# A change to a kernel

A Trainium2 kernel in Tile. Each change is traced through the code before it is run; then its result is given, and at the end why.

## The kernel

This version passes the check below. Parts that the changes do not touch are left out, as marked.

~~~python
from contextlib import ExitStack
from itertools import chain
import concourse.bass as bass
import concourse.tile as tile
from concourse import mybir
from concourse.bass import ds, ts
from concourse.masks import make_identity
from concourse._compat import with_exitstack
FP = mybir.dt.float32
BF = mybir.dt.bfloat16
F16 = mybir.dt.float16
I32 = mybir.dt.int32
U8 = mybir.dt.uint8
AF = mybir.ActivationFunctionType
ALU = mybir.AluOpType
AX = mybir.AxisListType
ET = mybir.EngineType
PSUM = bass.MemoryType.PSUM
DRAM = bass.MemoryType.DRAM
P = 128
D = 128
DE = 64
H = 8
EPS = 1e-5
SLOPE = 0.2
SUPER = 8
WIN = 42
QUAD = 4
UNIT = (2, 3, 4)
RING = 70
RROWS = 16
UNIT_TILES = 14
LANES = 8
QBLOCKS = 10
TABS = 3
OUT = 128
STR = 5
DIG = 10
PIECE = 100
ROW = 2 * D + 1
MARK = 2048.0
MAGIC = float(3 << 22)
NGRP = 4
AHEAD_GRP = 6
NB = 4
FIRST = 1
BEHIND = 3
AHEAD = 115
LEAD = 4
SURE = 3.75
CHUNKS = ((95, 7), (73, 7), (68, 6), (57, 5), (46, 4), (37, 3), (27, 3))
BECAUSE = "worked out within these bounds on the chip"
def _ceil(a, b):
    return -(-a // b)
def interleave(*jobs):
    jobs = [[g, max(n, 1), 0] for g, n in jobs]
    while jobs:
        job = min(jobs, key=lambda j: (j[2] + 0.5) / j[1])
        try:
            next(job[0])
            job[2] += 1
        except StopIteration:
            jobs.remove(job)
def some_steps(job, n):
    for _ in range(n):
        next(job, None)
        yield
class Later:
    def __init__(self):
        self.now = 0
        self.todo = {}
    def after(self, steps, job):
        self.todo.setdefault(self.now + steps, []).append(job)
    def step(self):
        self.now += 1
        for job in self.todo.pop(self.now, []):
            job()
    def rest(self):
        while self.todo:
            self.step()
            yield
@with_exitstack
def kernel_body(ctx: ExitStack, tc: tile.TileContext, n_edges, x, src, dst, ea, w_nv, w_qt, w_kt,
                    w_et, a1, a2, rows, cols, b2, out):
    nc = tc.nc
    NP = x.shape[0]
    NTN = NP // P
    NT = src.shape[1]
    NG = NT // SUPER
    NBIN = DIG * DIG
    assert NTN <= NBIN <= OUT and 2 * 5 * DIG <= NBIN and NG <= 512 and NP >= WIN
    chunks = []
    g0 = 0
    whole = sum(n for n, _ in CHUNKS)
    for i, (n, _) in enumerate(CHUNKS):
        n = NG - g0 if i == len(CHUNKS) - 1 else max(1, round(NG * n / whole))
        chunks.append((g0, n))
        g0 += n
    NC = len(chunks)
    means = [(min((g0 + n) * SUPER * P, n_edges) - g0 * SUPER * P) / NTN for g0, n in chunks]
    tiles_of = []
    for c in reversed(range(NC)):
        mean = sum(means[c:])
        needed = mean + SURE * mean ** 0.5 - P * sum(tiles_of)
        tiles_of.insert(0, max(_ceil(int(needed) + 1, P), CHUNKS[c][1]))
    chunks = [(g0, n, t, NTN * t) for (g0, n), t in zip(chunks, tiles_of)]
    unit_of = [max(u for u in UNIT if u == UNIT[0] or u * t <= UNIT_TILES) for t in tiles_of]
    units_in = [_ceil(NTN, u) for u in unit_of]
    sizes = [max(t for _, _, _, t in chunks[c::TABS]) * P for c in range(TABS)]
    assert all(chunks[c][3] * P == sizes[c] for c in range(TABS)) and all(u in UNIT for u in unit_of)
    base_of = [sum(sizes[:c % TABS]) for c in range(NC)]
    most_cols = max(n for _, n, _, _ in chunks) * SUPER
    spare = sum(sizes)
    assert all((n * SUPER) % (8 * STR) in (0, *range(LANES, 8 * STR)) for _, n, _, _ in chunks)
    from_slot = []
    carried = 0
    for c in range(TABS):
        mean = means[c] + carried
        carried = max(0, mean - tiles_of[c] * P)
        from_slot.append(min(tiles_of[c] * P, 8 * int((mean - SURE * mean ** 0.5) / 8)))
        assert 0 <= tiles_of[c] * P - from_slot[c] <= 2 * P
    room = [from_slot[c] if c < TABS else tiles_of[c] * P for c in range(NC)]
    most_tiles = max(u * t for u, t in zip(unit_of, tiles_of))
    NU = max(units_in)
    def quads_of(ct, nb):
        apart = [(s * ct + a, s * ct + min(a + QUAD, ct)) for s in range(nb) for a in range(0, ct, QUAD)]
        whole = [(a, min(a + QUAD, nb * ct)) for a in range(0, nb * ct, QUAD)]
        return apart if len(apart) == len(whole) else whole
    units = []
    start = 0
    for c, (_, _, ct, _) in enumerate(chunks):
# ... lines 132 to 137 left out
        for u in range(units_in[c]):
            nb = min(un, NTN - u * un)
            units.append({"c": c, "u": u, "b": u * un, "nb": nb, "ct": ct, "n": nb * ct, "quads": quads_of(ct, nb),
                          "nq": nq, "lag": lag, "start": start})
            start += nq
    first_unit = [sum(units_in[:c]) for c in range(NC)]
    const = ctx.enter_context(tc.tile_pool(name="const", bufs=1))
    keep = ctx.enter_context(tc.tile_pool(name="keep", bufs=1))
    dram = ctx.enter_context(tc.tile_pool(name="dram", bufs=1, space=DRAM))
    hn_tab = dram.tile([NP, D], FP, name="hn_tab")
    q_tab = dram.tile([NP, 3 * D], BF, name="q_tab")
    kv_tab = dram.tile([NP, 6 * D], BF, name="kv_tab")
    off_d = dram.tile([NT, P], U8, name="off_d")
    pl_d = dram.tile([4 * most_tiles, P], U8, name="pl_d")
    qrow_d = dram.tile([P, NT], I32, name="qrow_d")
    flag_d = dram.tile([P, NT], FP, name="flag_d")
    tab = dram.tile([spare + 8 * STR * P, ROW], FP, name="tab")
    late = ctx.enter_context(tc.tile_pool(name="late", bufs=1))
# ... lines 156 to 159 left out
    def wait_for(ins, other, reason):
        tc.add_manual_dep(ins, other.name, mybir.DependencyInfo(mybir.DependencyClass.Sync, mybir.DependencyReason.DATA),
                          reason=reason)
    def clear_ends(c):
        size = chunks[c][2] * P
        k = size - from_slot[c]
        for b in range(NTN if k > 0 else 0):
            at = base_of[c] + (b + 1) * size
            i = nc.sync.dma_start(out=tab[at - k:at, :].rearrange("(p j) r -> p (j r)", j=2), in_=blank[0:k // 2, :])
            for other in chain(*sent[:c]):
                tc.declare_no_dep(i.ins, other, reason="edges of the chunks before take no slot that is zeroed")
            ends_of[c].append(i.ins)
            yield
    ident = const.tile([P, P], FP, name="ident")
    make_identity(nc, ident)
    ident_b = const.tile([P, P], BF, name="ident_b")
    nc.vector.tensor_copy(ident_b, ident)
    minus_b = const.tile([P, P], BF, name="minus_b")
    nc.vector.tensor_scalar(minus_b, ident, -1.0, None, op0=ALU.mult)
    ones = const.tile([P, P], FP, name="ones")
    nc.vector.memset(ones, 1.0)
    scratch = ExitStack()
    once = scratch.enter_context(tc.tile_pool(name="once", bufs=1))
    first = once.tile([P, P], FP, name="first")
    nc.gpsimd.memset(first, 1.0)
    nc.gpsimd.affine_select(out=first, in_=first, compare_op=ALU.is_gt, fill=0.0, base=0,
                            pattern=[[1, P]], channel_multiplier=-1)
    nc.vector.scalar_tensor_tensor(first, ident, MARK, first, op0=ALU.mult, op1=ALU.add)
    first_b = const.tile([P, P], F16, name="first_b")
    nc.vector.tensor_copy(first_b, first)
    rest_b = const.tile([P, P], F16, name="rest_b")
    nc.vector.tensor_sub(rest_b, ones, first)
    def iota(name, n, base, step, mult, kind=FP, p=P, pattern=None):
        i = once.tile([p, n], I32, name=name + "_i")
        nc.gpsimd.iota(i, pattern=pattern or [[step, n]], base=base, channel_multiplier=mult)
        f = const.tile([p, n], kind, name=name)
        nc.vector.tensor_copy(f, i)
        return f
    slot_of = [iota(f"slot_of{c}", ct, 0, 1, ct) for c, (_, _, ct, _) in enumerate(chunks)]
    filled = [late.tile([P, NTN], FP, name=f"filled{c}") for c in range(3)]
    carry = [late.tile([P, NTN], FP, name=f"carry{c}") for c in range(2)]
    hole = late.tile([P, 8], FP, name="hole")
    hole_i = late.tile([P, 8], I32, name="hole_i")
    zeros = late.tile([P, ROW], FP, name="zeros")
    nc.vector.memset(zeros, 0.0)
    shift_of = [late.tile([P, 1], FP, name=f"shift_of{c}") for c in range(2)]
    iota_f = iota("iota_f", P, 1, 1, 0)
    bins_f = iota("bins_f", NBIN, 0, 1, 0)
    bins_b = const.tile([P, NBIN, STR], BF, name="bins_b")
    nc.vector.tensor_copy(bins_b, bins_f.unsqueeze(2).to_broadcast([P, NBIN, STR]))
    edge_f = iota("edge_f", 8 * STR, 0, P, 1)
    part1 = iota("part1", 1, 1, 0, 1)
    row_f = iota("row_f", 1, 0, 0, 1, p=STR * DIG)
    tens_f = iota("tens_f", DIG, 0, STR, 0, p=STR * DIG)
    rows_in = const.tile([STR * DIG, DIG], FP, name="rows_in")
    nc.vector.tensor_scalar(tens_f, tens_f, row_f, None, op0=ALU.subtract)
    nc.vector.tensor_scalar(rows_in, tens_f, 0.0, None, op0=ALU.is_le)
    nc.vector.scalar_tensor_tensor(rows_in, tens_f, -float(STR), rows_in, op0=ALU.is_gt, op1=ALU.mult)
    same = const.tile([STR * DIG, STR], FP, name="same")
    first_row = once.tile([STR * DIG, 1], FP, name="first_row")
# ... lines 220 to 222 left out
    third = const.tile([P, 1], FP, name="third")
# ... lines 224 to 228 left out
    a2_sb = const.tile([P, 32], FP, name="a2_sb")
    nc.vector.memset(a2_sb, 0.0)
    nc.scalar.dma_start(out=a2_sb[:, :H], in_=a2)
    b2_col = const.tile([P, 1], FP, name="b2_col")
# ... lines 233 to 236 left out
    w_ea = const.tile([P, 2, D], FP, name="w_ea")
    pools = [ctx.enter_context(tc.tile_pool(name="count", bufs=2)), ctx.enter_context(tc.tile_pool(name="plan", bufs=1)),
             ctx.enter_context(tc.tile_pool(name="ps_c", bufs=1, space=PSUM))]
    beside = []
    def pools_of(c):
        return beside if c == 1 else pools
    ps_t = ctx.enter_context(tc.tile_pool(name="ps_t", bufs=1, space=PSUM))
    t_bank = ps_t.tile([P, 512], FP, name="t_bank")
    with tc.tile_pool(name="bias_row", bufs=1) as bp:
        b2_row = bp.tile([1, 4, 32], FP, name="b2_row")
# ... lines 247 to 254 left out
    beta3 = const.tile([3, D], BF, name="beta3")
# ... lines 256 to 258 left out
    place1 = keep.tile([P, NT], U8, name="place1")
    block = keep.tile([P, NT], U8, name="block")
    base_i = keep.tile([1, NG], I32, name="base_i")
    trips = keep.tile([1, NC + 1], I32, name="trips")
    left = keep.tile([P, 1], FP, name="left")
    nc.vector.memset(left, 0.0)
    t_end = n_edges // P
    live = keep.tile([P, NT - t_end + 1], FP, name="live")
    slots = {}
    bounds = {}
    def index(c):
        g0, n, _, _ = chunks[c]
        t0, m = g0 * SUPER, n * SUPER
        raw_src, raw_dst = (xp.tile([P, most_cols], I32, name=name)[:, :m] for name in ("raw_src", "raw_dst"))
# ... lines 273 to 275 left out
        whole, f, offset = (xp.tile([P, most_cols + STR], FP, name=name)[:, :m] for name in ("whole", "f", "offset"))
# ... lines 277 to 284 left out
        head = xp.tile([1, NG], FP, name="head")
# ... lines 286 to 293 left out
        nc.vector.scalar_tensor_tensor(raw_src, f, float(P), whole, op0=ALU.mult, op1=ALU.add)
        inside = xp.tile([P, most_cols + STR], FP, name="whole")[:, :m]
# ... lines 296 to 298 left out
        nc.vector.scalar_tensor_tensor(inside, offset, float(WIN), inside, op0=ALU.is_lt, op1=ALU.mult)
# ... lines 300 to 309 left out
        for k, at in enumerate(range(0, m, QUAD * P)):
# ... lines 311 to 315 left out
            off_t = xp.tile([P, QUAD, P], U8, name=f"off_t{k % 2}")
# ... lines 317 to 325 left out
    def index_steps(c):
        return 12 + 2 * _ceil(chunks[c][1] * SUPER, QUAD * P)
    def whole_run():
        if t_end < NT:
            e_i = xp.tile([P, NT - t_end], I32, name="e_i")
            nc.gpsimd.iota(e_i, pattern=[[P, NT - t_end]], base=t_end * P, channel_multiplier=1)
            nc.vector.tensor_scalar(live[:, :NT - t_end], e_i, float(n_edges), None, op0=ALU.is_lt)
        bound_i = xp.tile([1, NG], I32, name="bound_i")
        nc.gpsimd.iota(bound_i, pattern=[[AHEAD, NG]], base=FIRST * NB * P - BEHIND * AHEAD - WIN, channel_multiplier=0)
        bounds["all"] = xp.tile([1, NG], FP, name="bound")
        nc.vector.tensor_scalar(bounds["all"], bound_i, float(NP - WIN), None, op0=ALU.min)
# ... lines 337 to 339 left out
    def count(c):
        g0, n, _, _ = chunks[c]
        cp, ip, ps_c = pools_of(c)
        hist = ps_c.tile([P, 512], FP, name="run")
# ... lines 344 to 348 left out
        for p0 in range(first_tile, last_tile, piece):
            w = min(piece, last_tile - p0)
            deep = ip.tile([P, piece], FP, name="f" if c == 0 else "deep")
            nc.vector.tensor_scalar(deep[:, :w], block[:, p0:p0 + w], 0.5, 1.0 / DIG, op0=ALU.add, op1=ALU.mult)
            nc.vector.tensor_scalar(deep[:, :w], deep[:, :w], -0.5, None, op0=ALU.add)
            nc.vector.tensor_scalar(deep[:, :w], deep[:, :w], MAGIC, None, op0=ALU.add)
            hi = cp.tile([P, piece], BF, name="hi")
# ... lines 356 to 358 left out
            lo = ip.tile([P, piece], BF, name="lo")
            if w % STR:
                nc.vector.memset(lo[:, w:], -1.0)
            nc.vector.scalar_tensor_tensor(lo[:, :w], hi[:, :w], -float(DIG), block[:, p0:p0 + w],
                                           op0=ALU.mult, op1=ALU.add)
            for t0 in range(0, w, wide):
                groups = _ceil(min(wide, w - t0), STR)
                if c == 0:
                    both = [xp.tile([P, wide * DIG], F16, name=f"one{i}_{t0 // wide % 2}") for i in range(2)]
                else:
                    one = cp.tile([P, NBIN, STR], F16, name="one").rearrange("p a b -> p (a b)")
                    both = [one[:, i * wide * DIG:(i + 1) * wide * DIG] for i in range(2)]
                two = []
                for v, o in zip((hi, lo), both):
                    o = o.rearrange("p (g b k) -> p g b k", b=DIG, k=STR)
                    nc.vector.tensor_tensor(
                        o[:, :groups], v[:, t0:t0 + groups * STR].rearrange("p (g k) -> p g k", k=STR).unsqueeze(2)
                        .to_broadcast([P, groups, DIG, STR]),
                        bins_b[:, :DIG, :].unsqueeze(1).to_broadcast([P, groups, DIG, STR]), op=ALU.is_equal)
                    two.append(o)
                yield
                for g in range(groups):
# ... lines 381 to 384 left out
        below[c] = so = pools_of(c)[1].tile([STR * DIG, STR + 1, DIG], FP, name="below")
        nc.vector.memset(so[:, 0, :], 0.0)
        nc.vector.tensor_mul(so[:, 1:, :], hist[:STR * DIG, :STR * DIG].rearrange("p (k b) -> p k b", k=STR),
                             same.unsqueeze(2).to_broadcast([STR * DIG, STR, DIG]))
        for k in range(2, STR + 1):
            nc.vector.tensor_add(so[:, k, :], so[:, k, :], so[:, k - 1, :])
        yield
    def over_rows(a):
        return rows_in[:, a:a + 1].to_broadcast([STR * DIG, P])
    def plan(c):
        ct = chunks[c][2]
        _, ip, ps_c = pools_of(c)
        bank = ps_c.tile([P, 512], FP, name="run")
# ... lines 398 to 401 left out
        least = ip.tile([P, 2], FP, name="least")
        here = filled[c % 3]
        if c == 0:
            nc.vector.tensor_reduce(least[:, 1:2], bank[:, 0:NTN], AX.X, ALU.max)
        else:
            nc.vector.tensor_add(here, bank[:, 0:NTN], carry[(c - 1) % 2])
            nc.vector.tensor_reduce(least[:, 1:2], here, AX.X, ALU.max)
        nc.vector.tensor_scalar(least[:, 1:2], least[:, 1:2], MARK, 1e6, op0=ALU.is_ge, op1=ALU.mult)
        nc.vector.tensor_scalar(here, bank[:, 0:NTN] if c == 0 else here, least[:, 1:2], None, op0=ALU.subtract)
        nc.vector.tensor_scalar(shift_of[c % 2], least[:, 1:2], base_of[c] - MARK, None, op0=ALU.add)
        if c < NC - 1:
            nc.vector.tensor_scalar(carry[c % 2], here, -float(ct * P), 0.0, op0=ALU.add, op1=ALU.max)
            nc.vector.tensor_scalar(carry[c % 2], carry[c % 2], float(room[c + 1]), None, op0=ALU.min)
        if c < TABS:
            nc.vector.tensor_reduce(least[:, 0:1], here, AX.X, ALU.min)
            nc.vector.tensor_scalar(trips[:, c:c + 1], least[0:1, 0:1], float(from_slot[c]), None, op0=ALU.is_lt)
        yield
    def clear_holes(c):
        ct = chunks[c][2]
        some = values(trips[0:1, c:c + 1], ET.Pool, 1)[0]
        for arm in tc.Switch({ET.Pool: some}, 2):
            for b in range(NTN if arm == 1 else 0):
                nc.gpsimd.tensor_scalar(hole[:, 0:ct], slot_of[c], filled[c % 3][:, b:b + 1], float(base_of[c] + b * ct * P - spare),
                                        op0=ALU.is_ge, op1=ALU.mult)
                nc.gpsimd.tensor_tensor(hole[:, 0:ct], hole[:, 0:ct], slot_of[c], op=ALU.add)
                nc.gpsimd.tensor_scalar(hole_i[:, 0:ct], hole[:, 0:ct], float(spare), None, op0=ALU.add)
                for j in range(ct):
                    i = nc.gpsimd.indirect_dma_start(
                        out=tab[:, :], out_offset=bass.IndirectOffsetOnAxis(ap=hole_i[:, j:j + 1], axis=0),
                        in_=zeros, in_offset=None)
                    for other in chain(sent[c - 1] if c else (), sent[c], sent[c + 1]):
                        tc.declare_no_dep(i.ins, other, reason="what is zeroed is no edge's slot")
                    holes_of[c].append(i.ins)
    def values(row, engine, high):
        return nc.values_load_multi_w_load_instructions(
            row, engines=[engine], min_val=0, max_val=high, skip_runtime_bounds_check_because=BECAUSE)[1]
    def place_slots(c):
        g0, n, ct, tiles = chunks[c]
# ... lines 440 to 442 left out
        slots[c] = [late.tile([P, batch], I32, name=f"slots{c % 2}_{k}") for k in range(_ceil(nt, batch))]
        flags = {}
        first_none = max(0, t_end - g0 * SUPER)
        run = ps_c.tile([P, 512], FP, name="run")
# ... lines 447 to 450 left out
        if c > 0:
            nc.vector.tensor_add(strips[:, :NTN, :], strips[:, :NTN, :],
                                 carry[(c - 1) % 2].unsqueeze(2).to_broadcast([P, NTN, STR]))
        ones_of = {}
        def select(t0):
            m = min(STR, nt - t0)
            one = cp.tile([P, NBIN, STR], F16, name="one")
            nc.vector.tensor_tensor(
                one[:, :, :m], bins_b[:, :, :m],
                block[:, g0 * SUPER + t0:g0 * SUPER + t0 + m].unsqueeze(1).to_broadcast([P, NBIN, m]), op=ALU.is_equal)
            ones_of[t0] = one[:, :, :m]
        def add(t0, matrix):
            o = ones_of[t0]
            nc.tensor.matmul(strips[:, :, :o.shape[2]], lhsT=matrix, rhs=o, start=False, stop=False, skip_group_check=True)
        to_put = []
        def put_flags():
            for t0, t1, rank in to_put:
                nc.sync.dma_start(out=flag_d[:, g0 * SUPER + t0:g0 * SUPER + t1], in_=rank[:, :t1 - t0])
            to_put.clear()
        def settle(t0, t1):
# ... lines 471 to 475 left out
            rank = cp.tile([P, 8 * STR], FP, name="rank")
            most = base_of[c] + ct * P
            nc.vector.tensor_scalar(rank[:, :m], num, float(most + (room[c + 1] if c < NC - 1 else 0)), None, op0=ALU.is_ge)
            nc.vector.scalar_tensor_tensor(rank[:, :m], blk, float(OUT), rank[:, :m], op0=ALU.is_ge, op1=ALU.max)
            to = cp.tile([P, 8 * STR], FP, name="to")
            if c < NC - 1:
                nxt = chunks[c + 1][2] * P
                far = cp.tile([P, 8 * STR], FP, name="far")
                nc.vector.tensor_scalar(far[:, :m], num, float(most), None, op0=ALU.is_ge)
                nc.vector.tensor_scalar(to[:, :m], blk, float(nxt - ct * P), float(base_of[c + 1] - most), op0=ALU.mult, op1=ALU.add)
                nc.vector.tensor_mul(far[:, :m], far[:, :m], to[:, :m])
# ... lines 487 to 496 left out
            some = cp.tile([P, 1], FP, name="some")
# ... lines 498 to 501 left out
        for t0 in range(0, nt, STR):
# ... lines 503 to 508 left out
            if t0 == done:
                flags[t0] = cp.tile([P, batch], FP, name="num")
# ... lines 511 to 518 left out
    def ready(c):
        yield from count(c)
        yield from plan(c)
        yield from place_slots(c)
    def ready_steps(c):
        nt = chunks[c][1] * SUPER
        return _ceil(nt, (8 if c == 0 else 5) * STR) + 4 + 2 * _ceil(nt, STR)
    def ready_planned():
        return _ceil(chunks[0][1] * SUPER, 8 * STR) + 3
    def ready_enough():
        return ready_steps(0) - 2 * _ceil(chunks[0][1] * SUPER, STR) + 2 * 8 + 1
    def nodes():
        xts, hns, partss, parts2s, tpos, hTs, means, sqs, rs, mp = {}, {}, {}, {}, {}, {}, {}, {}, {}, {}
        size = {b: min(NB, NTN - b * NB) for b in range(_ceil(NTN, NB))}
        def load(b):
            n = size[b]
            xts[b] = np_.tile([P, NB, D], FP, name="xt")
            nc.sync.dma_start(out=xts[b][:, :n, :], in_=x_c[:, b * NB:b * NB + n, :])
        def centre(b):
            n, y = size[b], xts[b][:, :size[b], :]
            mean = np_.tile([P, NB], FP, name="mean_n")
            nc.vector.tensor_reduce(mean[:, :n], y, AX.X, ALU.add)
            nc.vector.tensor_scalar(mean[:, :n], mean[:, :n], 1.0 / D, None, op0=ALU.mult)
            nc.vector.tensor_sub(y, y, mean[:, :n].unsqueeze(2).to_broadcast([P, n, D]))
        def square(b):
            n = size[b]
            sqs[b] = np_.tile([P, NB, D], FP, name="sq_n")
            nc.scalar.activation(sqs[b][:, :n, :], xts[b][:, :n, :], AF.Square)
        def spread(b):
            n = size[b]
            var = np_.tile([P, NB], FP, name="var_n")
            nc.vector.tensor_reduce(var[:, :n], sqs.pop(b)[:, :n, :], AX.X, ALU.add)
            rs[b] = np_.tile([P, NB], FP, name="rstd_n")
            nc.vector.tensor_scalar(rs[b][:, :n], var[:, :n], 1.0 / D, EPS, op0=ALU.mult, op1=ALU.add)
        def root(b):
            nc.scalar.activation(rs[b][:, :size[b]], rs[b][:, :size[b]], AF.Sqrt)
        def scale(b):
            n, y = size[b], xts[b][:, :size[b], :]
            r = rs.pop(b)
            nc.vector.reciprocal(r[:, :n], r[:, :n])
            nc.vector.tensor_mul(y, y, r[:, :n].unsqueeze(2).to_broadcast([P, n, D]))
        def turn(b):
            tpos[b] = tps.tile([P, NB, P], FP, name="tp")
            xt = xts.pop(b)
            for j in range(size[b]):
                nc.tensor.transpose(tpos[b][:, j, :], xt[:, j, :], ident)
        def relu(b):
            n = size[b]
            hTs[b] = np_.tile([P, NB, P], FP, name="hT")
            nc.scalar.activation(hTs[b][:, :n, :], tpos.pop(b)[:, :n, :], AF.Relu)
            hns[b] = np_.tile([P, NB, D], FP, name="hn")
            partss[b] = np_.tile([P, NB, 3, D], BF, name="parts")
            parts2s[b] = np_.tile([P, NB, 3, 2 * D], BF, name="parts2")
        def project(b, j):
            mp[b, j] = mps.tile([P, 4, D], FP, name="mp")
            nc.tensor.matmul(mp[b, j].rearrange("p a d -> p (a d)"), lhsT=hTs[b][:, j, :],
                             rhs=w_all.rearrange("p a d -> p (a d)"), start=True, stop=False, skip_group_check=True)
        def biases(b, j):
            m = mp[b, j]
            nc.vector.tensor_add(m[:, 1:4:2, :], m[:, 1:4:2, :], bias_all[:, 1:4:2, :])
            nc.vector.tensor_add(hns[b][:, j, :], m[:, 0, :], bias_all[:, 0, :])
        def part(b, j, s):
            nc.scalar.activation(parts2s[b][:, j, s, :], mp[b, j][:, 2:4, :], AF.Copy)
            if s < 2:
                nc.vector.tensor_copy(partss[b][:, j, s, :], mp[b, j][:, 1, :])
            else:
                nc.scalar.activation(partss[b][:, j, s, :], mp[b, j][:, 1, :], AF.Copy)
        def take(b, j, s):
            nc.tensor.matmul(mp[b, j][:, 2:4, :], lhsT=minus_b, rhs=parts2s[b][:, j, s, :], start=False, stop=False,
                             skip_group_check=True)
            nc.tensor.matmul(mp[b, j][:, 1, :], lhsT=minus_b, rhs=partss[b][:, j, s, :], start=False, stop=s == 1,
                             skip_group_check=True)
        def store(b):
            t0, n = b * NB, size[b]
            i = nc.scalar.dma_start(out=kv_c[:, t0:t0 + n, :], in_=parts2s.pop(b)[:, :n].rearrange("p t s d -> p t (s d)"))
            for other in win_loads:
                tc.declare_no_dep(i.ins, other, reason="windows before lie in nodes that were done by then")
            nc.scalar.dma_start(out=hn_c[:, t0:t0 + n, :], in_=hns.pop(b)[:, :n, :])
            nc.scalar.dma_start(out=q_c[:, t0:t0 + n, :], in_=partss.pop(b)[:, :n].rearrange("p t s d -> p t (s d)"))
            stored[0] += n
        when = {}
        def at(t, order, job, *args):
            when.setdefault(t, []).append((order, len(when.get(t, ())), job, args))
# ... lines 602 to 623 left out
    acc = ctx.enter_context(tc.tile_pool(name="acc", bufs=1)).tile([P, NTN, D], FP, name="acc")
    most = late.tile([P, 1], FP, name="most")
    sums = late.tile([P, 1], FP, name="sums")
    less_of = [late.tile([P, NU], FP, name=f"less_of{c}") for c in range(2)]
    nothing = late.tile([P, 1], FP, name="nothing")
    nc.vector.memset(nothing, 1e30)
    sums_of = [late.tile([P, NU], FP, name=f"sums_of{c}") for c in range(2)]
    def sum_chunk(c, most_in):
# ... lines 632 to 635 left out
        if c > 0:
            fade = late.tile([P, 1], FP, name="fade_sums")
# ... lines 638 to 641 left out
        part = late.tile([P, 1], FP, name="part_sums")
# ... lines 643 to 645 left out
    def newest(top_of, old, new, pool):
        top = pool.tile([P, 1], FP, name="top")
        nc.vector.tensor_reduce(top, top_of, AX.X, ALU.max)
        nc.tensor.transpose(t_bank[0:1, 0:P], top, ident)
        top1 = pool.tile([1, 1], FP, name="top1")
        nc.vector.tensor_reduce(top1, t_bank[0:1, 0:P], AX.X, ALU.max)
        nc.tensor.matmul(t_bank[:, 0:1], lhsT=ones[0:1, :], rhs=top1, start=True, stop=True)
        shift = pool.tile([P, 2], FP, name="shift")
# ... lines 654 to 656 left out
        fade = pool.tile([P, 1], FP, name="fade")
        nc.scalar.activation(fade, shift[:, 1:2], AF.Exp, bias=shift[:, 0:1], scale=1.0)
        return fade, shift[:, 0:1]
    rring = ctx.enter_context(tc.tile_pool(name="pr", bufs=1)).tile([P, RROWS, ROW], FP, name="row")
    main = ctx.enter_context(ExitStack())
    p2 = main.enter_context(tc.tile_pool(name="p2", bufs=3))
    p1 = main.enter_context(tc.tile_pool(name="p1", bufs=2))
    ps_row = main.enter_context(tc.tile_pool(name="ps_row", bufs=2, space=PSUM))
    xp = setup.enter_context(tc.tile_pool(name="index", bufs=1))
# ... lines 666 to 668 left out
    np_ = setup.enter_context(tc.tile_pool(name="nodes", bufs=2))
# ... lines 670 to 672 left out
    weights = setup.enter_context(tc.tile_pool(name="weights", bufs=1))
    blank = weights.tile([P, 2 * ROW], FP, name="blank")
    nc.vector.memset(blank, 0.0)
    w_all = weights.tile([P, 4, D], FP, name="w_all")
    bias_all = weights.tile([P, 4, D], FP, name="bias_all")
    with tc.tile_pool(name="prep", bufs=1) as prep, tc.tile_pool(name="prep_ps", bufs=1, space=PSUM) as pps:
        row_bc = prep.tile([P, 3, D], FP, name="row_bc")
# ... lines 680 to 683 left out
        a1_sb = prep.tile([P, 3, D], FP, name="a1_sb")
        nc.sync.dma_start(out=a1_sb, in_=a1.rearrange("(s p) d -> p s d", p=P))
        wt = prep.tile([P, 3, D], FP, name="wt")
        for i, w in enumerate((w_qt, w_kt, w_et)):
            nc.sync.dma_start(out=wt[:, i, :], in_=w)
        col = prep.tile([P, 3], FP, name="col")
        nc.sync.dma_start(out=col, in_=cols)
        fold = pps.tile([P, 4, D], FP, name="fold")
# ... lines 692 to 696 left out
        colb = prep.tile([P, 3, P], FP, name="colb")
        for i in range(3):
            nc.vector.tensor_copy(colb[:, i, :], col[:, i:i + 1].to_broadcast([P, P]))
        bias_ps = pps.tile([P, D], FP, name="bias_ps")
# ... lines 701 to 706 left out
        mean = prep.tile([P, 4], FP, name="mean_w")
# ... lines 708 to 712 left out
        beta = prep.tile([1, D], FP, name="beta")
        beta_parts = prep.tile([1, 3, D], BF, name="beta_parts")
# ... lines 715 to 720 left out
    tps = setup.enter_context(tc.tile_pool(name="t_ps", bufs=1, space=PSUM))
    mps = setup.enter_context(tc.tile_pool(name="m_ps", bufs=2, space=PSUM))
    beside += [setup.enter_context(tc.tile_pool(name="count1", bufs=2)), setup.enter_context(tc.tile_pool(name="plan1", bufs=1)),
               setup.enter_context(tc.tile_pool(name="ps_c1", bufs=1, space=PSUM))]
    def nodes_for(g):
        while stored[0] * P < min(NP, FIRST * NB * P + AHEAD * (g - BEHIND)):
            next(node_steps)
    def first_nodes():
        while stored[0] < FIRST * NB and next(node_steps, 0) is None:
            yield
# ... lines 731 to 761 left out
    def first_stage():
# ... lines 763 to 767 left out
        def load(g):
# ... lines 769 to 771 left out
            ea_g = p2.tile([P, halves * P], FP, name="ea_t")
# ... lines 773 to 775 left out
            kv = p2.tile([3 * WIN, 2 * D], BF, name="kv")
# ... lines 777 to 779 left out
            offs = p2.tile([3 * WIN, SUPER * P], U8, name="offs")
# ... lines 781 to 783 left out
        def select(g):
            ea_g, kv, offs = got[g]
            sel = p1.tile([3 * WIN, SUPER * P], BF, name="sel")
            for k in range(2):
                part = ts(k, halves * P)
                nc.vector.tensor_scalar(sel[:, part], offs[:, part], third[:3 * WIN, :], None, op0=ALU.is_equal)
            got[g] = ea_g, kv, sel
        def evict(g, k, bank):
            at = (g * halves + k) * 2 % RROWS
            row = rring[:, at:at + 2, :]
            if k % 2 == 0:
                nc.scalar.activation(rring[:, at:at + 4, 0:1].rearrange("p (k b) r -> p k (b r)", b=2),
                                     place1[:, g * SUPER:(g + 1) * SUPER].rearrange("p (b k) -> p k b", b=2)[:, k:k + 2, :],
                                     AF.Copy)
            nc.scalar.activation(row[:, :, 1:ROW], bank, AF.Copy)
            for b in range(2):
                scatter(chunk_of[g], g, b * halves + k, row[:, b, :])
# ... lines 801 to 803 left out
        for g in range(NG):
            for k in range(halves):
                later.step()
                ea_g, kv, sel = got[g]
                bank = ps_row.tile([P, 2, 2 * D], FP, name="row_ps")
# ... lines 809 to 823 left out
    def second_stage():
        rows_of, qws, plss, state = {}, {}, {}, {}
        held = pb.tile([P, RING, ROW], FP, name="rows_of")
        held_q = pb.tile([P, QBLOCKS, 3 * D], BF, name="qw")
        state["s_ps"] = ps_s.tile([P, 512], FP, name="s_ps")
# ... lines 829 to 843 left out
        def load_q(i):
            b, nb = units[i]["b"], units[i]["nb"]
            qws[i] = held_q[:, q_place[i]:q_place[i] + nb, :]
            nc.sync.dma_start(out=qws[i], in_=q_tab.rearrange("(p t) d -> p t d", p=P)[:, b:b + nb, :])
        def places(i):
            n = units[i]["n"]
            nc.tensor.transpose(t_bank[:n, 0:P], rows_of[i][:, 0:n, 0:1].rearrange("p j r -> p (j r)"), ident)
        def put_places(i):
            n = units[i]["n"]
            plT = p3.tile([most_tiles, P], U8, name=f"plT{i % 2}")
            nc.scalar.activation(plT[:n, :], t_bank[:n, 0:P], AF.Copy)
            at = i % 4 * most_tiles
            queue = nc.sync if units[i]["c"] == NC - 1 else nc.scalar
            queue.dma_start(out=pl_d[at:at + n, :], in_=plT[:n, :])
        def spread_places(i):
            n = units[i]["n"]
            plss[i] = p1.tile([P, most_tiles * P], U8, name="pls")
            at = i % 4 * most_tiles
            nc.sync.dma_start(out=plss[i][:, 0:n * P], in_=pl_d[at:at + n, :].rearrange("t e -> (t e)").unsqueeze(0)
                              .to_broadcast([P, n * P]))
        def select(i):
            n = units[i]["n"] * P
            size = QUAD * P if units[i]["c"] < NC - 1 else n
            sel = p1.tile([P, most_tiles * P], BF, name="sel_q")
            for a in range(0, n, size):
                b = min(a + size, n)
                nc.vector.tensor_scalar(sel[:, a:b], plss[i][:, a:b], part1, None, op0=ALU.is_equal)
            plss[i] = sel
        def turn(i, q):
            a, b = units[i]["quads"][q]
            ct = units[i]["ct"]
            h_ps = ps_h.tile([P, QUAD * P], FP, name="h_ps")
# ... lines 876 to 879 left out
            for s in range(a // ct, (b - 1) // ct + 1):
                x0, x1 = max(a, s * ct), min(b, (s + 1) * ct)
                for k in range(3):
                    nc.tensor.matmul(h_ps[:, (x0 - a) * P:(x1 - a) * P], lhsT=qws[i][:, s, ts(k, D)],
                                     rhs=plss[i][:, x0 * P:x1 * P], start=False, stop=k == 2, skip_group_check=True)
        def steep(i, q):
            a, b = units[i]["quads"][q]
            m = b - a
            h_ps = state.pop((i, q))[:, 0:m * P]
            low = p3.tile([P, QUAD * P], FP, name="low")[:, 0:m * P]
            nc.scalar.activation(low, h_ps, AF.Copy, scale=SLOPE)
            nc.vector.tensor_max(rows_of[i][:, a:b, 1:D + 1],
                                 h_ps.rearrange("p (j e) -> p j e", j=m), low.rearrange("p (j e) -> p j e", j=m))
        def heads_of(i):
            n = units[i]["n"]
            for r in range(4):
                nc.tensor.matmul(state["s_ps"][32 * r:32 * (r + 1), 0:n * 32].rearrange("p (t e) -> p t e", t=n), lhsT=a2_sb,
                                 rhs=rows_of[i][:, 0:n, 1 + 32 * r:1 + 32 * (r + 1)], start=True, stop=True,
                                 skip_group_check=True)
        def add_bias(i):
            n = 32 * units[i]["n"]
            state["z"] = p3.tile([P, most_tiles * 32], FP, name="z")
            nc.scalar.activation(state["z"][:, 0:n], state["s_ps"][:, 0:n], AF.Identity, bias=b2_col)
        def by_slot(i):
            n = 32 * units[i]["n"]
            state["zt"] = p3.tile([P, most_tiles * 32], FP, name="zt")
            nc.vector.transpose(state["zt"][:, 0:n], state["z"][:, 0:n])
        def scores(i):
            w = units[i]
            c, b, nb, ct, n = w["c"], w["b"], w["nb"], w["ct"], w["n"]
            none = ps.tile([P, most_tiles], FP, name="none")[:, 0:n]
            nc.vector.tensor_tensor(none.rearrange("p (u j) -> p u j", u=nb), slot_of[c].unsqueeze(1).to_broadcast([P, nb, ct]),
                                    filled[c % 3][:, b:b + nb].unsqueeze(2).to_broadcast([P, nb, ct]), op=ALU.is_ge)
            summed = ps.tile([P, most_tiles], FP, name="summed")[:, 0:n]
# ... lines 914 to 916 left out
            state["score", i] = score = ps.tile([P, most_tiles], FP, name="score")
            state["top"] = ps.tile([P, 1], FP, name="top_of")
            nc.vector.tensor_tensor_reduce(score[:, 0:n], summed, none, 1.0, -3e38, op0=ALU.add, op1=ALU.max,
                                           accum_out=state["top"])
        def spread_top(i):
            nc.tensor.matmul(state["s_ps"][:, 0:P], lhsT=state["top"].to_broadcast([P, P]), rhs=ident, is_transpose=True,
                             start=True, stop=True, skip_group_check=True)
        def before(i):
            return less_of[units[i - 1]["c"] % 2][:, units[i - 1]["u"]:units[i - 1]["u"] + 1] if i > 0 else nothing
        def greatest(i):
            c, u = units[i]["c"], units[i]["u"]
            nc.vector.tensor_scalar(state["s_ps"][:, 0:P], state["s_ps"][:, 0:P], -1.0, before(i), op0=ALU.mult, op1=ALU.min,
                                    accum_out=less_of[c % 2][:, u:u + 1])
        def pieces(i):
            w = units[i]
            old = unit_of[w["c"] - 1]
            return w["b"] // old, (w["b"] + w["nb"] - 1) // old - w["b"] // old + 1
        def exponentials(i):
            c, u, n = units[i]["c"], units[i]["u"], units[i]["n"]
            score = state["score", i][:, 0:n]
            less = less_of[c % 2][:, u:u + 1]
            nc.scalar.activation(score, score, AF.Exp, bias=less, accum_out=sums_of[c % 2][:, u:u + 1])
            if c > 0:
                u0, k = pieces(i)
                state["fade", i] = ps.tile([P, UNIT[-1]], FP, name="fade_of")
                nc.scalar.activation(state["fade", i][:, 0:k], less_of[1 - c % 2][:, u0:u0 + k], AF.Exp, bias=less, scale=-1.0)
        def add_weights(c):
            sum_chunk(c, p3.tile([P, NU], FP, name="most_in"))
        def weights(i, q):
            state["w", i, q] = ws = []
            a, b = units[i]["quads"][q]
            for t in range(a, b):
                w = pw.tile([P, P], FP, name="w")
                ws.append(w)
                if units[i]["c"] == NC - 1 and t == b - 1:
                    state["peak", i, q] = w, t
                    continue
                nc.vector.tensor_scalar(w, iota_f, rows_of[i][:, t, 0:1], state["score", i][:, t:t + 1],
                                        op0=ALU.is_equal, op1=ALU.mult)
        def peaks(i, q):
            w, t = state.pop(("peak", i, q))
            nc.scalar.activation(w, iota_f, AF.Abs, bias=rows_of[i][:, t, 0:1], scale=-1.0)
            nc.scalar.activation(w, w, AF.Relu, bias=state["score", i][:, t:t + 1], scale=-4.0)
        def products(i, q):
            ct = units[i]["ct"]
            if q == 0:
                state["o_ps"] = ps_o.tile([P, 512], FP, name="o_ps")
            for t, w in enumerate(state.pop(("w", i, q)), units[i]["quads"][q][0]):
                nc.tensor.matmul(state["o_ps"][:, ts(t // ct, D)], lhsT=w, rhs=rows_of[i][:, t, D + 1:ROW], start=t == 0,
                                 stop=t % ct == ct - 1, skip_group_check=True)
        def add_sums(i):
            w = units[i]
            c, b, nb = w["c"], w["b"], w["nb"]
            state.pop(("score", i))
            if c == 0:
# ... lines 972 to 982 left out
        def at(when, turn_, job, *args):
            plan_of.setdefault(when, []).append((turn_, len(plan_of[when]) if when in plan_of else 0, job, args))
# ... lines 985 to 1019 left out
    def ring(size, length, done):
        place, owner, free = [], [None] * size, []
        for i, w in enumerate(units):
            at = place[-1] + length(units[i - 1]) if i else 0
            if at + length(w) > size:
                at = 0
            place.append(at)
            free.append(max((done(units[j]) for j in owner[at:at + length(w)] if j is not None), default=None))
            owner[at:at + length(w)] = [i] * length(w)
        return place, free
# ... lines 1030 to 1037 left out
    def load_at(i):
        return load_times[i]
    def all_sums():
        nu, un = units_in[NC - 1], unit_of[NC - 1]
        most_in = late.tile([P, NU], FP, name="most_in")
        most_of = late.tile([P, nu, un], FP, name="most_of")
        nc.vector.tensor_scalar(most, less_of[(NC - 1) % 2][:, nu - 1:nu], -1.0, None, op0=ALU.mult)
        sum_chunk(NC - 1, most_in)
        nc.vector.tensor_copy(most_of, most_in[:, 0:nu].unsqueeze(2).to_broadcast([P, nu, un]))
        return most_of.rearrange("p u b -> p (u b)")[:, 0:NTN]
    def count_left():
        nc.tensor.matmul(t_bank[:, 0:1], lhsT=ones, rhs=left, start=True, stop=True)
        nc.vector.tensor_scalar(trips[:, NC:NC + 1], t_bank[0:1, 0:1], 0.0, None, op0=ALU.is_gt)
    flag_of = []
    def any_left():
        flag_of.append(nc.values_load(trips[0:1, NC:NC + 1], min_val=0, max_val=1, skip_runtime_bounds_check_because=BECAUSE))
        yield
    def other_edges(most_of):
        with tc.tile_pool(name="others", bufs=1) as op, tc.tile_pool(name="others_ps", bufs=1, space=PSUM) as ops_:
            for arm in tc.Switch(flag_of[0], 2):
                if arm == 0:
                    continue
                with tc.For_i(0, NG, 1) as g:
                    b2_bc = op.tile([P, H], FP, name="b2_bc")
                    nc.sync.dma_start(out=b2_bc, in_=b2.to_broadcast([P, H]))
                    nc.vector.tensor_scalar(b2_bc, b2_bc, bend / H, None, op0=ALU.mult)
                    ea_t = op.tile([P, halves * P], FP, name="ea_t")
                    nc.sync.dma_start(out=ea_t, in_=ea.rearrange("g p f -> p g f")[:, ds(g, 1), :].rearrange("p a f -> p (a f)"))
                    to = op.tile([P, SUPER], I32, name="to_n")
                    nc.sync.dma_start(out=to, in_=dst[:, ds(g * SUPER, SUPER)])
                    qrow = op.tile([P, SUPER], I32, name="qrow_n")
                    nc.sync.dma_start(out=qrow, in_=qrow_d[:, ds(g * SUPER, SUPER)])
                    flag = op.tile([P, SUPER], FP, name="flag")
                    nc.sync.dma_start(out=flag, in_=flag_d[:, ds(g * SUPER, SUPER)])
                    qf = op.tile([P, SUPER], FP, name="qf")
                    nc.vector.tensor_copy(qf, qrow)
                    blk = op.tile([P, SUPER], FP, name="blk")
# ... lines 1075 to 1078 left out
                    pl = op.tile([P, SUPER], FP, name="pl")
                    nc.vector.scalar_tensor_tensor(pl, blk, -float(P), qf, op0=ALU.mult, op1=ALU.add)
                    row_f = op.tile([P, SUPER], FP, name="row_f")
# ... lines 1082 to 1084 left out
                    z = op.tile([P, SUPER, H], FP, name="z_n")
                    v = op.tile([P, SUPER, D], FP, name="v_n")
                    for k in range(SUPER):
                        kv = op.tile([P, 6 * D], BF, name="kv_n")
                        nc.gpsimd.indirect_dma_start(out=kv, out_offset=None, in_=kv_tab[:, :],
                                                     in_offset=bass.IndirectOffsetOnAxis(ap=to[:, k:k + 1], axis=0))
                        qr = op.tile([P, 3 * D], BF, name="qr")
                        nc.gpsimd.indirect_dma_start(out=qr, out_offset=None, in_=q_tab[:, :],
                                                     in_offset=bass.IndirectOffsetOnAxis(ap=qrow[:, k:k + 1], axis=0))
                        whole = op.tile([P, 2 * D], FP, name="whole_n")
# ... lines 1095 to 1101 left out
                        bank = ops_.tile([P, 512], FP, name="bank")
# ... lines 1103 to 1105 left out
                        low = op.tile([P, D], FP, name="low_n")
                        nc.vector.tensor_scalar(low, hid, SLOPE, None, op0=ALU.mult)
                        nc.vector.tensor_max(hid, hid, low)
                        bank = ops_.tile([P, 512], FP, name="bank")
                        nc.tensor.transpose(bank[:, 0:P], hid, ident)
                        hT = op.tile([P, P], FP, name="hT_n")
                        nc.vector.tensor_copy(hT, bank[:, 0:P])
                        bank = ops_.tile([P, 512], FP, name="bank")
# ... lines 1114 to 1116 left out
                    sc = op.tile([P, SUPER], FP, name="sc")
                    nc.vector.tensor_reduce(sc, z, AX.X, ALU.add)
                    nc.vector.tensor_scalar(sc, sc, 1.0 / bend, None, op0=ALU.mult)
                    none = op.tile([P, SUPER], FP, name="none_n")
# ... lines 1121 to 1124 left out
                    part = op.tile([P, 1], FP, name="part_n")
# ... lines 1126 to 1131 left out
                    with tc.For_i(0, NTN, 1) as b:
                        here = op.tile([P, SUPER], FP, name="here")
                        nc.vector.tensor_tensor(here, blk, bins_f[:, ds(b, 1)].to_broadcast([P, SUPER]), op=ALU.is_equal)
                        bank = ops_.tile([P, 512], FP, name="bank")
                        for k in range(SUPER):
                            w = op.tile([P, P], FP, name="w_n")
# ... lines 1138 to 1146 left out
    def fetch(k, pair):
        t0, n = groups[k]
        tiles.append(pair)
        xt, hn = pair
        nc.sync.dma_start(out=hn, in_=hn_v[:, t0:t0 + n, :])
        nc.sync.dma_start(out=xt, in_=x_v[:, t0:t0 + n, :])
    def fetch_early():
        for k in range(early):
            at = 2 * NGRP * D * k
            fetch(k, [spare_rows[:, at + i * NGRP * D:at + (i + 1) * NGRP * D].rearrange("p (t d) -> p t d", t=NGRP)
                      for i in range(2)])
            yield
# ... lines 1159 to 1162 left out
    for c in range(NC + 1):
# ... lines 1164 to 1186 left out
        if c == 0:
# ... lines 1188 to 1192 left out
            pb = main.enter_context(tc.tile_pool(name="pb", bufs=1))
            ps = main.enter_context(tc.tile_pool(name="ps", bufs=5))
            pq = main.enter_context(tc.tile_pool(name="pq", bufs=4))
            pw = main.enter_context(tc.tile_pool(name="pw", bufs=8))
            p3 = main.enter_context(tc.tile_pool(name="p3", bufs=1))
            ps_h = main.enter_context(tc.tile_pool(name="ps_h", bufs=2, space=PSUM))
            ps_s = main.enter_context(tc.tile_pool(name="ps_s", bufs=1, space=PSUM))
            ps_o = main.enter_context(tc.tile_pool(name="ps_o", bufs=1, space=PSUM))
# ... lines 1201 to 1207 left out
    with tc.tile_pool(name="last", bufs=1, reuse_waits="tile") as lp:
        gamma = lp.tile([P, D], FP, name="gamma")
        ones3 = lp.tile([3, P], BF, name="ones3")
        nc.vector.memset(ones3, 1.0)
        def fetch_late(k):
            fetch(k, [lp.tile([P, NGRP, D], FP, name=f"{v}{k}")[:, :groups[k][1], :] for v in ("xt", "hn")])
# ... lines 1214 to 1222 left out
        rinv = lp.tile([P, 1], FP, name="rinv")
        nc.vector.reciprocal(rinv, t_bank[:, 0:1])
        nc.vector.tensor_scalar(part_of, part_of, rinv, None, op0=ALU.mult)
        var = lp.tile([P, NTN], FP, name="var")
        with tc.tile_pool(name="out_ps", bufs=5, space=PSUM) as ops_:
            for k, ((t0, n), (xt, hn)) in enumerate(zip(groups, tiles)):
# ... lines 1229 to 1232 left out
                bank = ops_.tile([P, NGRP, D], FP, name="out_ps")[:, :n, :]
# ... lines 1234 to 1251 left out
def kernel(x, src, dst, edge_attr_64, **weights):
# ... lines 1253 to 1260 left out
    def columns(v):
        return np.ascontiguousarray(np.pad(v, (0, edges - e)).reshape(edges // P, P).T)
# ... lines 1263 to 1279 left out
    ins = [nc.dram_tensor(f"in_{k}", a.shape, mybir.dt.from_np(a.dtype), kind="ExternalInput").ap()
           for k, a in arrays.items()]
    out = nc.dram_tensor("out", (nodes, D), FP, kind="ExternalOutput").ap()
# ... lines 1283 to 1287 left out
~~~

## The check

Each version is built for the chip and then run in the instruction-level simulator with its race detector on. The run must end, and the outputs must be finite and agree with the reference within bounds. A version can fail by a data race, a semaphore race, a deadlock, NaN or inf, wrong values, a read of memory that it has not written, or a refusal by the build. The simulator fills memory that was never written with NaN and refuses most reads of bytes that still belong to an earlier tile. Tile gives a tile its slot at its first write; tiles of one tag take their slots in the order in which the code first writes them, while other ready work may be reordered; a deadlock over slots is found when the kernel is built. The race detector takes semaphore waits and drains, with what follows from them, as order. Queue order serves between TensorE's matmuls and transposes, except in the row-tile case below; on another engine it does not order a compute instruction's write after an earlier compute instruction's read, whatever the distance. It also counts as data races, when nothing orders them, two engines on one PSUM bank and 32-partition quadrant, reads included; two matmuls from different row tiles of one tiling mode into one bank and quadrant; and two Pool instructions in which different Q7 cores both read or both write the same 16 partitions, the cores being counted from each operand's start partition. A wait on an engine's compute instruction covers its earlier compute instructions. Most reads of SBUF or PSUM bytes last written under another tensor's name are refused, padding included.

## Change 1, to the kernel above

~~~diff
--- before.py
+++ after.py
@@ -27,11 +27,11 @@
 WIN = 42
 QUAD = 4
 UNIT = (2, 3, 4)
-RING = 70
+RING = 72
 RROWS = 16
-UNIT_TILES = 14
+UNIT_TILES = 12
 LANES = 8
-QBLOCKS = 10
+QBLOCKS = 12
 TABS = 3
 OUT = 128
 STR = 5
@@ -45,10 +45,10 @@
 NB = 4
 FIRST = 1
 BEHIND = 3
-AHEAD = 115
+AHEAD = 140
 LEAD = 4
 SURE = 3.75
-CHUNKS = ((95, 7), (73, 7), (68, 6), (57, 5), (46, 4), (37, 3), (27, 3))
+CHUNKS = ((57, 4), (43, 4), (43, 4), (43, 3), (33, 3), (33, 3), (33, 3), (33, 3), (33, 3), (33, 3), (19, 2))
 BECAUSE = "worked out within these bounds on the chip"
 def _ceil(a, b):
     return -(-a // b)
@@ -117,7 +117,7 @@
     for c in range(TABS):
         mean = means[c] + carried
         carried = max(0, mean - tiles_of[c] * P)
-        from_slot.append(min(tiles_of[c] * P, 8 * int((mean - SURE * mean ** 0.5) / 8)))
+        from_slot.append(min(tiles_of[c] * P, 8 * int((mean - SURE * mean ** 0.5) / 8) if c != 1 else tiles_of[c] * P - 256))
         assert 0 <= tiles_of[c] * P - from_slot[c] <= 2 * P
     room = [from_slot[c] if c < TABS else tiles_of[c] * P for c in range(NC)]
     most_tiles = max(u * t for u, t in zip(unit_of, tiles_of))
@@ -196,7 +196,7 @@
         nc.vector.tensor_copy(f, i)
         return f
     slot_of = [iota(f"slot_of{c}", ct, 0, 1, ct) for c, (_, _, ct, _) in enumerate(chunks)]
-    filled = [late.tile([P, NTN], FP, name=f"filled{c}") for c in range(3)]
+    filled = [late.tile([P, NTN], FP, name=f"filled{c}") for c in range(4)]
     carry = [late.tile([P, NTN], FP, name=f"carry{c}") for c in range(2)]
     hole = late.tile([P, 8], FP, name="hole")
     hole_i = late.tile([P, 8], I32, name="hole_i")
@@ -400,7 +400,7 @@
                              stop=a == DIG - 1, skip_group_check=True)
         yield
         least = ip.tile([P, 2], FP, name="least")
-        here = filled[c % 3]
+        here = filled[c % 4]
         if c == 0:
             nc.vector.tensor_reduce(least[:, 1:2], bank[:, 0:NTN], AX.X, ALU.max)
         else:
@@ -414,14 +414,14 @@
             nc.vector.tensor_scalar(carry[c % 2], carry[c % 2], float(room[c + 1]), None, op0=ALU.min)
         if c < TABS:
             nc.vector.tensor_reduce(least[:, 0:1], here, AX.X, ALU.min)
-            nc.vector.tensor_scalar(trips[:, c:c + 1], least[0:1, 0:1], float(from_slot[c]), None, op0=ALU.is_lt)
+            nc.vector.tensor_scalar(trips[:, c:c + 1], least[0:1, 0:1], 1e9, None, op0=ALU.is_lt)
         yield
     def clear_holes(c):
         ct = chunks[c][2]
         some = values(trips[0:1, c:c + 1], ET.Pool, 1)[0]
         for arm in tc.Switch({ET.Pool: some}, 2):
             for b in range(NTN if arm == 1 else 0):
-                nc.gpsimd.tensor_scalar(hole[:, 0:ct], slot_of[c], filled[c % 3][:, b:b + 1], float(base_of[c] + b * ct * P - spare),
+                nc.gpsimd.tensor_scalar(hole[:, 0:ct], slot_of[c], filled[c % 4][:, b:b + 1], float(base_of[c] + b * ct * P - spare),
                                         op0=ALU.is_ge, op1=ALU.mult)
                 nc.gpsimd.tensor_tensor(hole[:, 0:ct], hole[:, 0:ct], slot_of[c], op=ALU.add)
                 nc.gpsimd.tensor_scalar(hole_i[:, 0:ct], hole[:, 0:ct], float(spare), None, op0=ALU.add)
@@ -909,7 +909,7 @@
             c, b, nb, ct, n = w["c"], w["b"], w["nb"], w["ct"], w["n"]
             none = ps.tile([P, most_tiles], FP, name="none")[:, 0:n]
             nc.vector.tensor_tensor(none.rearrange("p (u j) -> p u j", u=nb), slot_of[c].unsqueeze(1).to_broadcast([P, nb, ct]),
-                                    filled[c % 3][:, b:b + nb].unsqueeze(2).to_broadcast([P, nb, ct]), op=ALU.is_ge)
+                                    filled[c % 4][:, b:b + nb].unsqueeze(2).to_broadcast([P, nb, ct]), op=ALU.is_ge)
             summed = ps.tile([P, most_tiles], FP, name="summed")[:, 0:n]
             zt = state["zt"][:, 0:32 * n].rearrange("p (t h) -> p t h", h=32)
             nc.vector.tensor_reduce(summed, zt[:, :, 0:H], AX.X, ALU.add, apply_absolute_value=True)
~~~

### Trace

**Step 1. Hunks in order.**
- `RING` 70→72 (`held`, tile `rows_of`), `UNIT_TILES` 14→12 (`unit_of`, `most_tiles`), `QBLOCKS` 10→12 (`held_q`).
- `AHEAD` 115→140: `nodes_for` and the `bound_i` iota.
- `CHUNKS`: 7 entries→11. This alters `tiles_of`, `units`, `trips`, `slot_of`, `slots`, `base_of` and `most_cols`.
- `from_slot[1]` becomes `tiles_of[1] * P - 256`: `room[1]` and `clear_ends(1)`.
- `filled`: 3 tiles→4. The index becomes `c % 4` in `plan`, `clear_holes` and `scores`.
- `trips[c]` compares with 1e9, so the Pool `Switch` in `clear_holes` changes its usual arm.

**Step 2. Chunk sizes and asserts.** Both lists sum to 403. The shapes are not printed. The old numbers (7,7,6,5,4,3,3) fit about 98 to 100 blocks of nodes, so 98 serves as a working value: about 10.45 edges per group per block.
- Run backwards. Last chunk: 197 + 3.75·14.0 = 249, so 2 tiles. c=9: 542+87−256 = 373, so 3. c=8 to c=3 need between 268 and 358, so 3 each. c=2: 431, so 4. c=1: 383, raised to 4 by its minimum. c=0: 485, so 4.
- Tiles are therefore 4,4,4,3×7,2.
- `chunks[c][3] * P == sizes[c]` holds for c<3, because the maximum of each stride-3 class is its first, 4-tile entry.
- The `(n * SUPER) % 40` remainders are multiples of 8, so each is 0 or at least 8.

**Step 3. `from_slot` assert.**
- c=0: mean 596, 596−91.5 gives 504, gap 8.
- c=1: 512−256 = 256, gap exactly 256, and `<= 2 * P` admits it.
- c=2: mean about 470, giving 384, gap 128.

`clear_ends(1)` has k=256 and reads `blank[0:128, :]`. `blank` is `[P, 2 * ROW]`, and the destination view `(p j) r` with j=2 is 128 rows of 2·ROW, so the shapes agree.

**Step 4. Does `room[1]`=256 strand edges?** The carry from chunk 0 is about 596−512 = 84 with a deviation near 24. Five deviations give about 205, below 256. Carried edges take slots below `carry`, hence below `from_slot[1]`. The ends zeroed are slots 256..511, so the `declare_no_dep` against `sent[:c]` in `clear_ends` still states a true fact.

**Step 5. Units.** `u * t <= 12` gives 3 blocks for 4 tiles, 4 blocks for 3 tiles and 4 for 2 tiles, so `most_tiles` is 12.
- `heads_of` uses 12·32 = 384 columns of a 512-column bank.
- `products` uses at most four 128-column blocks of `o_ps`, exactly one bank.
- `quads_of(4,3)`: both lists have 3 entries, so quads stay in their blocks. `quads_of(3,4)`: 4 against 3, so it takes `whole`. `quads_of(2,4)`: 4 against 2, so it takes `whole`, and a quad covers two blocks.
- The loop over `s` in `turn` splits quad (0,4) with ct=2 into x0..x1 = 0..2 and 2..4. In `products`, `start=t == 0` is the only clear of the bank, and later blocks find clear bits. The Trainium skill's PSUM page says the first such matmul clears the bits of the whole 2 KiB bank, so this remains right for ct=2.
- `pieces` at the 3-to-4 change: blocks 4..7 over old units of 3 give u0=1, k=2. The most is 3, within `UNIT[-1]` = 4.

**Step 6. Rings.** `RING`=72 holds six 12-tile units. `QBLOCKS`=12 holds four 3-block or three 4-block units. `ring` wraps when `at + length(w) > size`, so no index passes the end. Part of the scheduling that consumes `free` is not printed. Both rings are single tiles, so reuse is ordered by Tile's tracked accesses.

**Step 7. Space.** Growth per partition: ring 2·257·4 = 2056 B, `held_q` 2·768 = 1536 B, one `filled` about 400 B, and four small `slot_of` tiles. Shrinkage: `pls` and `sel_q` (two buffers each) 512 + 1024 B, `z`/`zt` 512 B, `slots` about 2 KB, and `less_of`/`sums_of` some 64 B each. Index tiles drop from 760 to 456 columns. No clear net growth appears, and the total cannot be formed.

**Step 8. `AHEAD`.** The same constant sets both sides. `bound` at g is 50+140g, and the window end is 512+140(g−3). `nodes_for` demands that same number of nodes stored. Sorted groups advance about 31 nodes each, so the bound at g=0 (50) and later does not bind. At the end of the 57-group chunk, `nodes_for(56)` has demanded 7932 nodes, not all. The old code reached about 10977 at g=94, also short of 12544 under the working value. The draining lines are left out, so no fault can be shown there.

**Step 9. `filled`.** `plan(c)` writes `filled[c % 4]`; `clear_holes(c)` and `scores` of chunk c read that same index. All three uses were changed. Four distinct names let `plan(c+3)` run without overwriting chunk c's values. `carry` and `shift_of` still alternate by two, with `ready` taking chunks through plan and placement in sequence.

**Step 10. Always-on holes.** `is_lt` 1e9 is true for any fill, so `trips` is 1, within `max_val` 1, and arm 1 runs for c=0,1,2.
- Index: empty slot s gives base + b·512 + s; filled gives spare + s ≤ spare + 511. `tab` has 5120 spare rows. `hole` has 8 columns and ct=4, so all is in bounds.
- `zeros` is set by a memset, and `filled` by `plan`.
- The operands of Pool's compute instructions here are SBUF only and start at partition 0, so in these every Q7 core stays on its own partitions. `hole` and `hole_i` reuse goes through Tile's dependencies.

**Step 11. Do the removed dependencies now race?** Holes omit ordering with `sent[c-1]`, `sent[c]` and `sent[c+1]`. Edges of c−1 in table c sit below `carry`, edges of c sit below `filled`, and edges of c+1 go to other tables. Real holes are therefore disjoint from them. The spare rows are shared: a scatter sending an edge to spare+0..511 would collide. `rank` sends only edges beyond their own table and the next chunk's `room` or with `blk >= OUT`. Overflow beyond `room` is many deviations away, and padding lies in the last chunk, outside `sent[0..3]`. An out-of-window edge in an early chunk could collide, but windows of 42 against a span near 31 make that unlikely. Hole writes among themselves repeat spare rows, yet no dependency between them is dropped. `clear_ends` against holes likewise stays ordered.

**Step 12. Initialisation.** Tables 0 to 2 have every slot filled, carried into, or zeroed before reuse. Later 3- and 2-tile layouts lie within the 4-tile extents, so leftovers are finite rows of `tab`.

**Step 13. Weighing.** No printed line yields a fault. The riskiest new access is the now-executed zeroing scatter into `tab`. It is closed by `slot_of[c]` compared with `filled[c % 4]` through `is_ge`, which leaves only unoccupied slots and in-range spare rows. The remaining doubt is a shared spare row, which would be a data race, and the unseen scheduling lines. The forecast is a pass.

Verdict before the run: it passes the check (chance of passing: 69 in 100).

### Result

The version passed the check.

## Why change 1 passed

A near version read memory that it had not written, or went out of bounds:

~~~text
OOBError: RegAP byte_offset=4294813696 out of bounds for memref kv_tab_65 with byte size max_offset=19267584
~~~

From that version to this one:

~~~diff
--- before.py
+++ after.py
@@ -46,5 +46,5 @@
 FIRST = 1
 BEHIND = 3
-AHEAD = 190
+AHEAD = 140
 LEAD = 4
 SURE = 3.75
@@ -118,5 +118,5 @@
         mean = means[c] + carried
         carried = max(0, mean - tiles_of[c] * P)
-        from_slot.append(min(tiles_of[c] * P, 8 * int((mean - SURE * mean ** 0.5) / 8)))
+        from_slot.append(min(tiles_of[c] * P, 8 * int((mean - SURE * mean ** 0.5) / 8) if c != 1 else tiles_of[c] * P - 256))
         assert 0 <= tiles_of[c] * P - from_slot[c] <= 2 * P
     room = [from_slot[c] if c < TABS else tiles_of[c] * P for c in range(NC)]
@@ -415,5 +415,5 @@
         if c < TABS:
             nc.vector.tensor_reduce(least[:, 0:1], here, AX.X, ALU.min)
-            nc.vector.tensor_scalar(trips[:, c:c + 1], least[0:1, 0:1], float(from_slot[c]), None, op0=ALU.is_lt)
+            nc.vector.tensor_scalar(trips[:, c:c + 1], least[0:1, 0:1], 1e9, None, op0=ALU.is_lt)
         yield
     def clear_holes(c):
~~~

The easiest place to break was the first group's window start. `bound_i` is generated with `base=FIRST * NB * P - BEHIND * AHEAD - WIN`, and `bounds["all"]` only applies `min` with `NP - WIN`. No printed line clamps it at zero.

With `AHEAD` 190 the base is 512 − 570 − 42 = −100 for group 0; group 1 is already at 90. The near version's message fits exactly. A `kv_tab` row is 6·128·2 = 1536 bytes, and 4294813696 − 2^32 = −153600 bytes, which is −100 rows. So the register held the negative bound as a row index. The consuming read is likely the window load into `kv`, whose lines are left out. No runtime bounds check on the loaded value would stop it where `skip_runtime_bounds_check_because=BECAUSE` is passed.

With `AHEAD` 140 the base is 512 − 420 − 42 = 50, and it grows by 140 per group, so every bound is non-negative. The original 115 gave 125.

The deciding rule comes from the code's arithmetic, and the message confirms it: `BEHIND * AHEAD + WIN` must not exceed `FIRST * NB * P`. Here that means `AHEAD` at most 156. The simulator's pass settles nothing about the chip.

The trace in hindsight. Step 8 decided it: it computed the bound at g=0 as 50, but it weighed whether nodes were stored in time and whether the bound binds, and did not ask whether the bound could go negative. Step 13 instead named the zeroing scatter as the riskiest access.

Step 5 is false in "The most is 3": four consecutive blocks over units of three touch two units at every start, so the most is 2, still within `UNIT[-1]`.

The result settles the space doubt of step 7 and, for these inputs in the simulator, the shared spare-row doubt of step 11. The message's `max_offset`, 19267584 / 1536 = 12544 rows, confirms the working value of 98 blocks. Step 8's sorted-group rate and step 11's overflow odds were guesses; step 7's `slots` saving rested on the left-out `batch`.

To carry over. When a look-ahead constant enters an index bound with a minus sign and only an upper clamp follows, evaluate the bound at the first group and check that it is not negative.
